# Conditioned Mamba scan, linear attention and FiLM output over two chunks

A Trainium2 kernel in raw Bass, and a series of changes to it. Each change is traced through the code, then its result is given.

The kernel handles 1024 tokens in two chunks of 512 columns, and each chunk runs 16 scan steps, so the main loops count 32 steps. For each step the tensor engine spreads one B row into `b_ps` and one C row into `c_ps`. The scalar engine writes `decay` and copies `b_ps` into `b_bc`, and GpSimd forms `drive`. The vector engine scans into `state` and weighs the result into `hc`, which the tensor engine adds up in `y_ps`. Rings of two or three slots and counting semaphores order the engines, while the projections and the attention of the chunks are placed in front of, between and behind the steps and share the banks `w0`, `w1` and `w2`.

## The inputs

The reference program's inputs, by name, type and shape:

~~~text
x: float32 [32, 32, 128]
cond_2048: float32 [32, 256]
mask_BxS_ik0: int32 [32, 32]
L0_cond_ln_g: float32 [128]
L0_cond_ln_b: float32 [128]
L0_cond_ada_w: float32 [384, 256]
L0_cond_ada_b: float32 [384]
L0_cond_in_proj_w: float32 [512, 128]
L0_cond_conv_w: float32 [256, 4]
L0_cond_conv_b: float32 [256]
L0_cond_x_proj_w: float32 [96, 256]
L0_cond_dt_proj_w: float32 [256, 64]
L0_cond_dt_proj_b: float32 [256]
L0_cond_A_log: float32 [256, 16]
L0_cond_D_param: float32 [256]
L0_cond_out_proj_w: float32 [128, 256]
L1_cond_norm_scale: float32 [128]
L1_cond_norm_bias: float32 [128]
L1_cond_Wq: float32 [128, 128]
L1_cond_bq: float32 [128]
L1_cond_Wk: float32 [128, 128]
L1_cond_bk: float32 [128]
L1_cond_Wv: float32 [128, 128]
L1_cond_bv: float32 [128]
L1_cond_film_emb_W: float32 [256, 256]
L1_cond_film_emb_b: float32 [256]
L1_cond_film_norm_scale: float32 [128]
L1_cond_film_norm_bias: float32 [128]
L1_cond_film_out_W: float32 [128, 128]
L1_cond_film_out_b: float32 [128]
~~~

## The kernel

This version passes the check below. Parts that the changes do not touch are left out, as marked.

~~~python
import concourse.bass as bass
from concourse import mybir
from contextlib import ExitStack
B, S, D = 32, 32, 128
DI, N, R, CONV = 256, 16, 64, 4
HEAD = 8
E = 256
EPS = 1e-5
P = 128
HALVES = DI // P
CHUNKS = 2
CB_ = B // CHUNKS
CT = CB_ * S
TILES = CT // P
TB = P // S
KC = E // P
PARTS = 3
BCR = 2 * N
MASKED = -1e30
PACK_ADA = [("cond", KC * B), ("ada_w", KC * 3 * D), ("ada_b", 3), ("ln_g", 1), ("ln_b", 1)]
PACK_SSM = [("ident", P), ("in_w", 2 * DI), ("conv_w", HALVES * CONV), ("conv_b", HALVES), ("xp_dt", HALVES * R),
            ("xp_bc", HALVES * PARTS * BCR), ("dt_w", DI), ("dt_b", HALVES), ("a_log", HALVES * N),
            ("d_skip", HALVES), ("sel_seed", BCR)]
PACK_ATT = [("out_w", HALVES * D), ("norm_s", 1), ("norm_b", 1), ("wq", D), ("wk", D), ("wv", D),
            ("film_w", KC * 2 * D), ("film_b", 2), ("fnorm_s", 1), ("fnorm_b", 1), ("fo_w", D), ("heads", D)]
def columns(pack):
    at, out = 0, {}
    for name, width in pack:
        out[name] = (at, at + width)
        at += width
    return out, at
def mamba_attention_kernel(nc, x, pack_ada, pack_ssm, pack_att, rows, key_rows, mask_row, mask_tok, film_ob, out):
    fp32, bf16, i32 = mybir.dt.float32, mybir.dt.bfloat16, mybir.dt.int32
    ALU, ACT, AX = mybir.AluOpType, mybir.ActivationFunctionType, mybir.AxisListType
    with ExitStack() as ctx:
        def sb(name, shape, dt=fp32):
            return ctx.enter_context(nc.sbuf_tensor(name, shape, dt))
        def pb(name, shape):
            return ctx.enter_context(nc.psum_tensor(name, shape, fp32))
        def sem(name):
            return ctx.enter_context(nc.semaphore(name))
# ... lines 42 to 54 left out
        def ada(name):
            return ada_sb[:, at_ada[name][0]:at_ada[name][1]]
        def ssm(name):
            return ssm_sb[:, at_ssm[name][0]:at_ssm[name][1]]
        def att(name):
            return att_sb[:, at_att[name][0]:at_att[name][1]]
# ... lines 61 to 94 left out
        def per_chunk(name, shape, dt=fp32):
            return [sb(f"{name}{c}", shape, dt) for c in range(CHUNKS)]
        def shared(name, shape, dt=fp32):
            return [sb(name, shape, dt)] * CHUNKS
        def norm_buffers(name, per_chunk):
            return {"stats": per_chunk(name + "_stats", [P, TILES, 6]), "mv": per_chunk(name + "_mv", [P, TILES, 2]),
                    "var": per_chunk(name + "_var", [P, TILES]), "rstd": per_chunk(name + "_rstd", [P, TILES]),
                    "hat": per_chunk(name + "_hat", [P, TILES, D])}
# ... lines 103 to 112 left out
        g = shared("g", [P, HALVES, CT])
        x1 = shared("x1", [P, TILES, D])
        x1b = shared("x1b", [P, TILES, D])
        x1n = shared("x1n", [P, CT])
        k_max = shared("k_max", [P, CB_])
        k_exp = shared("k_exp", [P, CT])
        k_sum = shared("k_sum", [P, CB_])
        k_den = shared("k_den", [P, CB_])
        k_inv = shared("k_inv", [P, CB_])
        k_soft = shared("k_soft", [P, CT])
        q_max = shared("q_max", [P, TILES * D // HEAD])
        q_exp = shared("q_exp", [P, TILES * D])
        q_sum = shared("q_sum", [P, TILES * D // HEAD])
        q_inv = shared("q_inv", [P, TILES * D // HEAD])
        v_sb = shared("v_sb", [P, TILES, D])
        q_cm = shared("q_cm", [P, CT])
        k_big = sb("k_big", [P, TILES, TB, D])
        kv = sb("kv", [P, TILES, TB, D])
        y1 = shared("y1", [P, TILES, D])
        fh = shared("fh", [P, CT])
        res = per_chunk("res", [P, TILES, D])
        RD, RB, RH, RC = 3, 2, 2, 3
        decay = sb("decay", [P, RD, HALVES, CT])
        b_bc = sb("b_bc", [P, RB, CT])
        drive = sb("drive", [P, RD, HALVES, CT])
        state = sb("state", [P, RH, HALVES, CT])
        hc = sb("hc", [P, RC, HALVES, CT])
        y_ps = [pb(f"y_ps{h}", [P, CT]) for h in range(HALVES)]
        c_ps = [pb(f"c_ps{i}", [P, CT]) for i in range(2)]
        b_ps = pb("b_ps", [P, CT])
        w0, w1, w2 = (pb(f"w{i}", [P, CT]) for i in range(3))
        x_in = [sem(f"x_in{c}") for c in range(CHUNKS)]
        ada_in, ssm_in, att_in, row_in, mask_in, out_done = (
            sem(n) for n in ("ada_in", "ssm_in", "att_in", "row_in", "mask_in", "out_done"))
        names = """cleared const_gp cond_ready ada_mm ada_biased ln_tmp_ready ln_affine gate_spread gate_mm gate_ready film_mm
            film_biased film_affine a_exp_ready a_ready mask_ready
            stat0 aggr0 var0 rstd0 hat0 hat0_T xg_ready xn_ready xz_mm conv_first conv_tap u_ready z_ready
            bc_mm bc_top bc_rest_ready bc_mid bc_ready dtr_mm dtr_ready dt_mm sp_read sp_exp_ready sp_ready dt_ready
            dtu_ready b_mm b_copied drive_ready decay_ready scan_done c_mm hc_ready y_mm
            g_ready proj_mm gated_ready x1_ready x1b_ready stat1 aggr1 var1 rstd1 hat1 hat1_T x1n_ready
            k_mm k_max_ready k_sub_ready k_exp_ready k_sum_ready k_den_ready k_inv_ready k_soft_ready
            q_mm q_max_ready q_sub_ready q_exp_ready q_sum_ready q_inv_ready v_mm v_ready
            q_T q_cm_ready k_T k_big_ready kv_mm kv_ready y1_mm y1_ready
            stat2 aggr2 var2 rstd2 hat2 hat2_T fm_ready fh_ready fs_ready fo_mm res_ready""".split()
        s = {name: sem(name) for name in names}
        def batches(ap):
            return ap.rearrange("p (b t) -> p b t", t=S)
        def over_steps(ap):
            return ap.unsqueeze(2).broadcast_to([P, CB_, S])
        def over_head(ap):
            return ap.unsqueeze(2).broadcast_to([P, TILES * D // HEAD, HEAD])
        def in_heads(ap):
            return ap.rearrange("p (g e) -> p g e", e=HEAD)
        def mine(c):
            return slice(c * CB_, (c + 1) * CB_)
        def tiled(ap):
            return ap.rearrange("p (t e) -> p t e", e=D)
        block = ctx.enter_context(nc.Block())
        @block.sync
        def _(sync):
            x_v = x.rearrange("(n p) d -> p n d", p=P)
            sync.dma_start(x_sb[:, 0:TILES, :], x_v[:, 0:TILES, :]).then_inc(x_in[0], 16)
            sync.dma_start(ssm_sb[:, :], pack_ssm).then_inc(ssm_in, 16)
            sync.dma_start(x_sb[:, TILES:, :], x_v[:, TILES:, :]).then_inc(x_in[1], 16)
            sync.dma_start(mask_row_i[:, :], mask_row).then_inc(mask_in, 16)
            sync.dma_start(mask_tok_i[:, :], mask_tok).then_inc(mask_in, 16)
            out_v = out.rearrange("(n p) d -> p n d", p=P)
            for c in range(CHUNKS):
                sync.wait_ge(s["res_ready"], c + 1)
                sync.dma_start(out_v[:, c * TILES:(c + 1) * TILES, :], res[c][:, :, :]).then_inc(out_done, 16)
            sync.wait_ge(out_done, 16 * CHUNKS)
        @block.gpsimd
        def _(gp):
            tt, ts = nc.gpsimd.tensor_tensor, nc.gpsimd.tensor_scalar
            def rstd(k, buf, c):
                gp.wait_ge(s[f"var{k}"], c + 1)
                if k == 0 and c == 0:
                    gp.wait_ge(s["cleared"], 4)
                tt(buf["rstd"][c][:, :], buf["var"][c][:, :], half_neg[:, :], ALU.pow).then_inc(s[f"rstd{k}"], 1)
            def scan_step(i):
                c = i // N
                if i % N == 0:
                    gp.wait_ge(s["dtu_ready"], c + 1)
                gp.wait_ge(s["b_copied"], i + 1)
                if i >= RD:
                    gp.wait_ge(s["scan_done"], i - RD + 1)
                tt(drive[:, i % RD, :, :], dtu[c][:, :, :],
                   b_bc[:, i % RB, :].unsqueeze(1).broadcast_to([P, HALVES, CT]), ALU.mult).then_inc(s["drive_ready"], 1)
            nc.gpsimd.memset(half_neg[:, :], -0.5).then_inc(s["cleared"], 1)
            nc.gpsimd.memset(decay[:, :, :, :].rearrange("p r h (b t) -> p (r h b) t", t=S)[:, :, 0:1], 0.0)\
# ... lines 203 to 212 left out
            for h in range(HALVES):
                ts(diag_d[:, h, :], ident, d_skip[:, h:h + 1], 0.0, ALU.mult, ALU.add).then_inc(s["const_gp"], 1)
            def late_sums(c):
                gp.wait_ge(s["x1_ready"], c + 1)
                gp.wait_ge(row_in, 48)
                tt(x1b[c][:, :, :], x1[c][:, :, :], film_ob_bc[:, :].unsqueeze(1).broadcast_to([P, TILES, D]),
                   ALU.add).then_inc(s["x1b_ready"], 1)
            def soft_keys(c):
                gp.wait_ge(s["k_inv_ready"], c + 1)
                tt(batches(k_soft[c][:, :]), batches(k_exp[c][:, :]), over_steps(k_inv[c][:, :]), ALU.mult)\
                    .then_inc(s["k_soft_ready"], 1)
# ... lines 224 to 241 left out
        def _(act):
            A = nc.scalar.activation
# ... lines 244 to 247 left out
            def conv_start(c):
                for h, bank in enumerate((w1, w2)):
                    act.wait_ge(s["xz_mm"], 4 * c + h + 1)
                    A(u[c][:, h, :], bank[:, :], ACT.Identity, bias=conv_b[:, h:h + 1],
                      scale=conv_w[:, h, CONV - 1:CONV]).then_inc(s["conv_first"], 1)
            def silus(c):
                for h in range(HALVES):
                    act.wait_ge(s["conv_tap"], HALVES * (CONV - 1) * c + HALVES * (CONV - 2) + h + 1)
                    A(u[c][:, h, :], u[c][:, h, :], ACT.Silu).then_inc(s["u_ready"], 1)
                for h, bank in enumerate((w0, w1)):
                    act.wait_ge(s["xz_mm"], 4 * c + 2 + h + 1)
                    A(z_s[c][:, h, :], bank[:, :], ACT.Silu).then_inc(s["z_ready"], 1)
            def project(c):
                act.wait_ge(s["bc_mm"], c + 1)
                A(bc_parts[c][:, :], w2[0:PARTS * BCR, :], ACT.Copy).then_inc(s["bc_top"], 1)
                act.wait_ge(s["dtr_mm"], c + 1)
                A(dt_r[c][:, :], w0[0:R, :], ACT.Copy).then_inc(s["dtr_ready"], 1)
            def softplus(c):
                nc.scalar.preload_act_table_set("natural_log_exp_and_others")
                for h, bank in enumerate((w1, w2)):
                    act.wait_ge(s["dt_mm"], HALVES * c + h + 1)
                    A(sp[c][:, h, :], bank[:, :], ACT.Abs, bias=dt_b[:, h:h + 1]).then_inc(s["sp_read"], 1)
                    A(dt[c][:, h, :], bank[:, :], ACT.Relu, bias=dt_b[:, h:h + 1]).then_inc(s["sp_read"], 1)
                act.wait_ge(s["sp_read"], 2 * HALVES * (c + 1))
                A(sp[c][:, :, :], sp[c][:, :, :], ACT.Exp, scale=-1.0).then_inc(s["sp_exp_ready"], 1)
                act.wait_ge(s["sp_exp_ready"], c + 1)
                A(sp[c][:, :, :], sp[c][:, :, :], ACT.Ln, bias=1.0).then_inc(s["sp_ready"], 1)
            def scan_step(i):
# ... lines 276 to 280 left out
                if i >= RD:
                    act.wait_ge(s["scan_done"], i - RD + 1)
                for h in range(HALVES):
                    A(batches(decay[:, i % RD, h, :])[:, :, 1:S], batches(dt[c][:, h, :])[:, :, 1:S], ACT.Exp,
                      scale=a_neg[:, h * N + n:h * N + n + 1]).then_inc(s["decay_ready"], 1)
                act.wait_ge(s["b_mm"], i + 1)
                if i >= RB:
                    act.wait_ge(s["drive_ready"], i - RB + 1)
                A(b_bc[:, i % RB, :], b_ps[:, :], ACT.Copy).then_inc(s["b_copied"], 1)
            def x1_affine(c):
                act.wait_ge(s["hat1_T"], c + 1)
                if c == 0:
                    act.wait_ge(att_in, 16)
                A(x1n[c][:, :], w1[:, :], ACT.Identity, bias=att("norm_b"), scale=att("norm_s"))\
                    .then_inc(s["x1n_ready"], 1)
            def values(c):
                act.wait_ge(s["v_mm"], c + 1)
                for t in range(TILES):
                    A(v_sb[c][:, t, :], tiled(w1[:, :])[:, t, :], ACT.Copy, scale=valid[:, c * TILES + t:c * TILES + t + 1])\
                        .then_inc(s["v_ready"], 1)
            def soft_exps(c):
                act.wait_ge(s["k_sub_ready"], c + 1)
                A(k_exp[c][:, :], k_exp[c][:, :], ACT.Exp).then_inc(s["k_exp_ready"], 1)
                act.wait_ge(s["q_sub_ready"], c + 1)
                A(q_exp[c][:, :], q_exp[c][:, :], ACT.Exp).then_inc(s["q_exp_ready"], 1)
            def turned(c):
                act.wait_ge(s["q_T"], c + 1)
                A(q_cm[c][:, :], w0[:, :], ACT.Copy).then_inc(s["q_cm_ready"], 1)
                act.wait_ge(s["k_T"], c + 1)
                act.wait_ge(s["cleared"], 4)
                if c:
                    act.wait_ge(s["kv_mm"], TILES * c)
                for j in range(TB):
                    A(k_big[j * S:(j + 1) * S, :, j, :], tiled(w2[j * S:(j + 1) * S, :]), ACT.Copy)\
                        .then_inc(s["k_big_ready"], 1)
            def film_silu(c):
                act.wait_ge(s["fh_ready"], c + 1)
                A(fh[c][:, :], fh[c][:, :], ACT.Silu).then_inc(s["fs_ready"], 1)
# ... lines 319 to 352 left out
        def _(dve):
            V = nc.vector
            def norm_stats(k, buf, c, src):
                for t in range(TILES):
                    V.bn_stats(buf["stats"][c][:, t, :], src(t)).then_inc(s[f"stat{k}"], 1)
                dve.wait_ge(s[f"stat{k}"], TILES * (c + 1))
                for t in range(TILES):
                    V.bn_aggr(buf["mv"][c][:, t, :], buf["stats"][c][:, t, :]).then_inc(s[f"aggr{k}"], 1)
                dve.wait_ge(s[f"aggr{k}"], TILES * (c + 1))
                V.tensor_scalar(buf["var"][c][:, :], buf["mv"][c][:, :, 1:2].rearrange("p t o -> p (t o)"), EPS, None,
                                ALU.add).then_inc(s[f"var{k}"], 1)
            def normalise(k, buf, c, src):
                dve.wait_ge(s[f"rstd{k}"], c + 1)
                for t in range(TILES):
                    V.tensor_scalar(buf["hat"][c][:, t, :], src(t), buf["mv"][c][:, t, 0:1], buf["rstd"][c][:, t:t + 1],
                                    ALU.subtract, ALU.mult).then_inc(s[f"hat{k}"], 1)
            def x_tile(c):
                return lambda t: x_sb[:, c * TILES + t, :]
            def adaptive(c):
                dve.wait_ge(s["hat0_T"], c + 1)
                V.tensor_tensor(batches(xn[c][:, :]), batches(w0[:, :]), over_steps(ln_mul[:, mine(c)]), ALU.mult)\
                    .then_inc(s["xg_ready"], 1)
                dve.wait_ge(s["xg_ready"], c + 1)
                V.tensor_tensor(batches(xn[c][:, :]), batches(xn[c][:, :]), over_steps(ln_add[:, mine(c)]), ALU.add)\
                    .then_inc(s["xn_ready"], 1)
            def conv_taps(c):
                for back in range(1, CONV):
                    for h, bank in enumerate((w1, w2)):
                        if back == 1:
                            dve.wait_ge(s["conv_first"], HALVES * c + h + 1)
                        else:
                            dve.wait_ge(s["conv_tap"], HALVES * ((CONV - 1) * c + back - 2) + h + 1)
                        V.scalar_tensor_tensor(
                            out=batches(u[c][:, h, :])[:, :, back:S], in0=batches(bank[:, :])[:, :, 0:S - back],
                            scalar=conv_w[:, h, CONV - 1 - back:CONV - back],
                            in1=batches(u[c][:, h, :])[:, :, back:S], op0=ALU.mult, op1=ALU.add)\
                            .then_inc(s["conv_tap"], 1)
            def split_bc(c):
                dve.wait_ge(s["bc_top"], c + 1)
                V.tensor_tensor(bc_rest[c][:, :], w2[0:PARTS * BCR, :], bc_parts[c][:, :], ALU.subtract)\
                    .then_inc(s["bc_rest_ready"], 1)
                dve.wait_ge(s["bc_rest_ready"], c + 1)
                for part in range(1, PARTS):
                    r = slice(part * BCR, (part + 1) * BCR)
                    V.tensor_copy(bc_parts[c][r, :], bc_rest[c][r, :]).then_inc(s["bc_mid"], 1)
                dve.wait_ge(s["bc_mid"], 2 * (c + 1))
                V.tensor_tensor(bc_parts[c][r, :], bc_rest[c][r, :], bc_parts[c][r, :], ALU.subtract)\
                    .then_inc(s["bc_ready"], 1)
            def steps(c):
                dve.wait_ge(s["sp_ready"], c + 1)
                V.tensor_tensor(dt[c][:, :, :], sp[c][:, :, :], dt[c][:, :, :], ALU.add).then_inc(s["dt_ready"], 1)
                dve.wait_ge(s["dt_ready"], c + 1)
                dve.wait_ge(s["u_ready"], HALVES * (c + 1))
                V.tensor_tensor(dtu[c][:, :, :], dt[c][:, :, :], u[c][:, :, :], ALU.mult).then_inc(s["dtu_ready"], 1)
            def scan(i):
                if i >= 0:
                    dve.wait_ge(s["decay_ready"], HALVES * (i + 1))
                    dve.wait_ge(s["drive_ready"], i + 1)
                    V.tensor_tensor_scan(state[:, i % RH, :, :].rearrange("p h t -> p (h t)"),
                                         decay[:, i % RD, :, :].rearrange("p h t -> p (h t)"),
                                         drive[:, i % RD, :, :].rearrange("p h t -> p (h t)"),
                                         0.0, ALU.mult, ALU.add).then_inc(s["scan_done"], 1)
            def weigh(i):
                dve.wait_ge(s["scan_done"], i + 1)
                dve.wait_ge(s["c_mm"], i + 1)
                if i >= RC:
                    dve.wait_ge(s["y_mm"], i - RC + 1)
                V.tensor_tensor(hc[:, i % RC, :, :], state[:, i % RH, :, :],
                                c_ps[i % 2][:, :].unsqueeze(1).broadcast_to([P, HALVES, CT]), ALU.mult)\
                    .then_inc(s["hc_ready"], 1)
            def gate_z(c):
                dve.wait_ge(s["y_mm"], N * (c + 1))
                dve.wait_ge(s["z_ready"], HALVES * (c + 1))
                for h in range(HALVES):
                    V.tensor_tensor(g[c][:, h, :], y_ps[h][:, :], z_s[c][:, h, :], ALU.mult).then_inc(s["g_ready"], 1)
            def residual(c):
                dve.wait_ge(s["proj_mm"], c + 1)
                dve.wait_ge(s["gate_ready"], 2)
                V.tensor_tensor(x1[c][:, :, :], tiled(w0[:, :]), gate_tok[:, c * TILES:(c + 1) * TILES, :], ALU.mult)\
                    .then_inc(s["gated_ready"], 1)
                dve.wait_ge(s["gated_ready"], c + 1)
                V.tensor_tensor(x1[c][:, :, :], x1[c][:, :, :], x_sb[:, c * TILES:(c + 1) * TILES, :], ALU.add)\
                    .then_inc(s["x1_ready"], 1)
                dve.wait_ge(s["x1_ready"], c + 1)
                norm_stats(1, ln1, c, lambda t: x1[c][:, t, :])
            def keys(c):
                dve.wait_ge(s["k_mm"], c + 1)
                V.tensor_reduce(k_max[c][:, :], batches(w2[:, :]), op=ALU.max, axis=AX.X).then_inc(s["k_max_ready"], 1)
                dve.wait_ge(s["k_max_ready"], c + 1)
                V.tensor_tensor(batches(k_exp[c][:, :]), batches(w2[:, :]), over_steps(k_max[c][:, :]), ALU.subtract)\
                    .then_inc(s["k_sub_ready"], 1)
            def queries(c):
                dve.wait_ge(s["q_mm"], c + 1)
                V.tensor_reduce(q_max[c][:, :], in_heads(w0[:, :]), op=ALU.max, axis=AX.X).then_inc(s["q_max_ready"], 1)
                dve.wait_ge(s["q_max_ready"], c + 1)
                V.tensor_tensor(in_heads(q_exp[c][:, :]), in_heads(w0[:, :]), over_head(q_max[c][:, :]), ALU.subtract)\
                    .then_inc(s["q_sub_ready"], 1)
            def key_sums(c):
                dve.wait_ge(s["k_exp_ready"], c + 1)
                V.tensor_reduce(k_sum[c][:, :], batches(k_exp[c][:, :]), op=ALU.add, axis=AX.X).then_inc(s["k_sum_ready"], 1)
                dve.wait_ge(s["k_sum_ready"], c + 1)
                V.scalar_tensor_tensor(out=k_den[c][:, :], in0=k_max[c][:, :], scalar=MASKED / 2, in1=k_sum[c][:, :],
                                       op0=ALU.is_ge, op1=ALU.mult).then_inc(s["k_den_ready"], 1)
                dve.wait_ge(s["k_den_ready"], c + 1)
                V.reciprocal(k_inv[c][:, :], k_den[c][:, :]).then_inc(s["k_inv_ready"], 1)
            def query_sums(c):
                dve.wait_ge(s["q_exp_ready"], c + 1)
                V.tensor_reduce(q_sum[c][:, :], in_heads(q_exp[c][:, :]), op=ALU.add, axis=AX.X)\
                    .then_inc(s["q_sum_ready"], 1)
                dve.wait_ge(s["q_sum_ready"], c + 1)
                V.reciprocal(q_inv[c][:, :], q_sum[c][:, :]).then_inc(s["q_inv_ready"], 1)
            def head_blocks(c, tiles):
                if c:
                    dve.wait_ge(s["y1_mm"], c)
                for t in tiles:
                    bank = (w1, w2, w0, w1)[t]
                    dve.wait_ge(s["kv_mm"], TILES * c + t + 1)
                    V.tensor_tensor(kv[:, t, :, :], tiled(bank[:, :]), heads.unsqueeze(1).broadcast_to([P, TB, D]),
                                    ALU.mult).then_inc(s["kv_ready"], 1)
            def attended(c):
                dve.wait_ge(s["y1_mm"], c + 1)
                dve.wait_ge(s["q_inv_ready"], c + 1)
                V.tensor_tensor(in_heads(y1[c][:, :, :].rearrange("p t e -> p (t e)")), in_heads(w2[:, :]),
                                over_head(q_inv[c][:, :]), ALU.mult).then_inc(s["y1_ready"], 1)
                dve.wait_ge(s["y1_ready"], c + 1)
                norm_stats(2, ln2, c, lambda t: y1[c][:, t, :])
            def film(c):
                dve.wait_ge(s["hat2_T"], c + 1)
                V.tensor_tensor(batches(fh[c][:, :]), batches(w0[:, :]), over_steps(film_mul[:, mine(c)]), ALU.mult)\
                    .then_inc(s["fm_ready"], 1)
                dve.wait_ge(s["fm_ready"], c + 1)
                V.tensor_tensor(batches(fh[c][:, :]), batches(fh[c][:, :]), over_steps(film_add[:, mine(c)]), ALU.add)\
                    .then_inc(s["fh_ready"], 1)
            def finish(c):
                dve.wait_ge(s["fo_mm"], c + 1)
                dve.wait_ge(s["x1b_ready"], c + 1)
                V.tensor_tensor(res[c][:, :, :], tiled(w1[:, :]), x1b[c][:, :, :], ALU.add).then_inc(s["res_ready"], 1)
            dve.wait_ge(x_in[0], 16)
            norm_stats(0, ln0, 0, x_tile(0))
            dve.wait_ge(s["ada_mm"], 1)
            V.tensor_tensor(adas[:, :, :], w1[:, 0:3 * B].rearrange("p (m b) -> p m b", b=B),
                            ada("ada_b").unsqueeze(2).broadcast_to([P, 3, B]), ALU.add).then_inc(s["ada_biased"], 1)
            dve.wait_ge(s["ada_biased"], 1)
            V.tensor_scalar(ln_mul[:, :], adas[:, 1, :], 1.0, ada("ln_g"), ALU.add, ALU.mult).then_inc(s["ln_affine"], 1)
            V.tensor_scalar(ln_tmp[:, :], adas[:, 1, :], 1.0, ada("ln_b"), ALU.add, ALU.mult).then_inc(s["ln_tmp_ready"], 1)
            dve.wait_ge(s["ln_tmp_ready"], 1)
            V.tensor_tensor(ln_add[:, :], ln_tmp[:, :], adas[:, 0, :], ALU.add).then_inc(s["ln_affine"], 1)
            normalise(0, ln0, 0, x_tile(0))
            dve.wait_ge(s["ln_affine"], 2)
# ... lines 502 to 504 left out
            dve.wait_ge(s["a_exp_ready"], 1)
            V.tensor_scalar(a_neg[:, :], a_exp[:, :], -1.0, None, ALU.mult).then_inc(s["a_ready"], 1)
            steps(0)
            def second_constants():
# ... lines 509 to 511 left out
                V.tensor_tensor(films[:, :, :], w0[:, 0:2 * B].rearrange("p (m b) -> p m b", b=B),
                                att("film_b").unsqueeze(2).broadcast_to([P, 2, B]), ALU.add).then_inc(s["film_biased"], 1)
                dve.wait_ge(s["film_biased"], 1)
                V.tensor_scalar(film_mul[:, :], films[:, 0, :], 1.0, att("fnorm_s"), ALU.add, ALU.mult)\
# ... lines 516 to 518 left out
                dve.wait_ge(s["film_affine"], 2)
                V.tensor_tensor(film_add[:, :], film_tmp[:, :], films[:, 1, :], ALU.add).then_inc(s["film_affine"], 1)
                dve.wait_ge(mask_in, 32)
                dve.wait_ge(s["cleared"], 3)
                V.tensor_scalar(key_rhs[0:1, :], mask_row_i[:, :], 1.0, MASKED, ALU.is_equal, ALU.mult)\
                    .then_inc(s["mask_ready"], 1)
                V.tensor_scalar(valid[:, :], mask_tok_i[:, :], 1.0, None, ALU.not_equal).then_inc(s["mask_ready"], 1)
            def gates(c, bank):
                dve.wait_ge(s["gate_mm"], c + 1)
                V.tensor_copy(gate_tok[:, c * TILES:(c + 1) * TILES, :], tiled(bank[:, :])).then_inc(s["gate_ready"], 1)
            for i in range(CHUNKS * N):
                c, n = i // N, i % N
# ... lines 531 to 589 left out
        def _(pe):
            mm = nc.tensor.matmul
            def turn(bank, src, done):
                for t in range(TILES):
                    last = nc.tensor.transpose(bank[:, t * P:(t + 1) * P], src(t), ident)
                last.then_inc(done, 1)
            def in_proj(c):
                pe.wait_ge(s["hat0"], TILES * (c + 1))
                if c:
                    pe.wait_ge(s["dtr_ready"], c)
                turn(w0, lambda t: ln0["hat"][c][:, t, :], s["hat0_T"])
            def in_proj_xz(c):
                pe.wait_ge(s["xn_ready"], c + 1)
                if c:
                    pe.wait_ge(s["sp_read"], 2 * HALVES * c)
                for m, bank in enumerate((w1, w2, w0)):
                    mm(bank[:, :], in_w[:, m, :], xn[c][:, :], start=True, stop=True).then_inc(s["xz_mm"], 1)
            def in_proj_last(c):
                pe.wait_ge(s["conv_tap"], HALVES * (CONV - 1) * (c + 1))
                mm(w1[:, :], in_w[:, 3, :], xn[c][:, :], start=True, stop=True).then_inc(s["xz_mm"], 1)
            def x_proj(c):
                pe.wait_ge(s["u_ready"], HALVES * (c + 1))
                for h in range(HALVES):
                    last = mm(w2[0:PARTS * BCR, :], xp_bc[:, h, :], u[c][:, h, :], start=(h == 0), stop=(h == HALVES - 1))
                last.then_inc(s["bc_mm"], 1)
                pe.wait_ge(s["z_ready"], HALVES * (c + 1))
                for h in range(HALVES):
                    last = mm(w0[0:R, :], xp_dt[:, h, :], u[c][:, h, :], start=(h == 0), stop=(h == HALVES - 1))
                last.then_inc(s["dtr_mm"], 1)
            def dt_proj(c):
                pe.wait_ge(s["dtr_ready"], c + 1)
                mm(w1[:, :], dt_w[:, 0, :], dt_r[c][:, :], start=True, stop=True).then_inc(s["dt_mm"], 1)
                pe.wait_ge(s["bc_rest_ready"], c + 1)
                mm(w2[:, :], dt_w[:, 1, :], dt_r[c][:, :], start=True, stop=True).then_inc(s["dt_mm"], 1)
            def spread(i):
                c, n = i // N, i % N
                if n == 0:
                    pe.wait_ge(s["bc_ready"], c + 1)
                if i == 0:
                    pe.wait_ge(s["const_gp"], 1)
                if i >= 1:
                    pe.wait_ge(s["b_copied"], i)
                mm(b_ps[:, :], sel[:, n, :], bc_parts[c][:, :], start=True, stop=True).then_inc(s["b_mm"], 1)
                if i >= 2:
                    pe.wait_ge(s["hc_ready"], i - 1)
                mm(c_ps[i % 2][:, :], sel[:, N + n, :], bc_parts[c][:, :], start=True, stop=True).then_inc(s["c_mm"], 1)
            def skip_term(c):
                pe.wait_ge(s["const_gp"], 1 + HALVES)
                if c:
                    pe.wait_ge(s["g_ready"], HALVES * c)
                for h in range(HALVES):
                    mm(y_ps[h][:, :], diag_d[:, h, :], u[c][:, h, :], start=True, stop=False)
            def sum_states(i):
                n = i % N
                pe.wait_ge(s["hc_ready"], i + 1)
                for h in range(HALVES):
                    last = mm(y_ps[h][:, :], ident, hc[:, i % RC, h, :], start=False, stop=(n == N - 1))
                last.then_inc(s["y_mm"], 1)
            def out_proj(c):
                pe.wait_ge(s["g_ready"], HALVES * (c + 1))
                if c == 0:
                    pe.wait_ge(s["film_biased"], 1)
                    pe.wait_ge(att_in, 16)
                else:
                    pe.wait_ge(s["fm_ready"], c)
                for t in range(TILES):
                    for h in range(HALVES):
                        last = mm(w0[:, t * D:(t + 1) * D], g[c][:, h, t * P:(t + 1) * P], out_w[:, h, :],
                                  start=(h == 0), stop=(h == HALVES - 1))
                last.then_inc(s["proj_mm"], 1)
            def turn_x1(c):
                pe.wait_ge(s["hat1"], TILES * (c + 1))
                if c == 0:
                    pe.wait_ge(s["gate_ready"], 1)
                else:
                    pe.wait_ge(s["res_ready"], c)
                turn(w1, lambda t: ln1["hat"][c][:, t, :], s["hat1_T"])
            def qkv(c):
                pe.wait_ge(s["x1n_ready"], c + 1)
# ... lines 669 to 671 left out
                    pe.wait_ge(s["gate_ready"], 2)
                else:
                    pe.wait_ge(s["y1_ready"], c)
                mm(w2[:, :], key_lhs[:, :], key_rhs[:, c * CT:(c + 1) * CT], start=True, stop=False)
                mm(w2[:, :], att("wk"), x1n[c][:, :], start=False, stop=True).then_inc(s["k_mm"], 1)
                pe.wait_ge(s["gated_ready"], c + 1)
                for bank, bias, weight, done in ((w0, bq_row, "wq", "q_mm"), (w1, bv_row, "wv", "v_mm")):
                    for t in range(TILES):
                        o = bank[:, t * D:(t + 1) * D]
                        mm(o, ones_row, bias, start=True, stop=False)
                        last = mm(o, x1n[c][:, t * P:(t + 1) * P], att(weight), start=False, stop=True)
                    last.then_inc(s[done], 1)
            def turn_qk(c):
                pe.wait_ge(s["q_exp_ready"], c + 1)
                turn(w0, lambda t: q_exp[c][:, t * P:(t + 1) * P], s["q_T"])
                pe.wait_ge(s["k_soft_ready"], c + 1)
                turn(w2, lambda t: k_soft[c][:, t * P:(t + 1) * P], s["k_T"])
            def key_values(c, tiles):
                pe.wait_ge(s["v_ready"], TILES * (c + 1))
                pe.wait_ge(s["k_big_ready"], TB * (c + 1))
                pe.wait_ge(s["q_cm_ready"], c + 1)
                for t in tiles:
                    bank = (w1, w2, w0, w1)[t]
                    if t == 3:
                        pe.wait_ge(s["kv_ready"], TILES * c + 1)
                    mm(bank[:, :], v_sb[c][:, t, :], k_big[:, t, :, :].rearrange("p j e -> p (j e)"),
                       start=True, stop=True).then_inc(s["kv_mm"], 1)
            def attend(c):
                for t in range(TILES):
                    pe.wait_ge(s["kv_ready"], TILES * c + max(t + 1, 2))
                    for j in range(TB):
                        last = mm(w2[j * S:(j + 1) * S, t * D:(t + 1) * D],
                                  q_cm[c][:, (t * TB + j) * S:(t * TB + j + 1) * S], kv[:, t, j, :],
                                  start=True, stop=True, tile_position=(0, j * S))
                last.then_inc(s["y1_mm"], 1)
            def turn_y(c):
                pe.wait_ge(s["hat2"], TILES * (c + 1))
                turn(w0, lambda t: ln2["hat"][c][:, t, :], s["hat2_T"])
            def film_out(c):
                pe.wait_ge(s["fs_ready"], c + 1)
                for t in range(TILES):
                    last = mm(w1[:, t * D:(t + 1) * D], fh[c][:, t * P:(t + 1) * P], att("fo_w"), start=True, stop=True)
                last.then_inc(s["fo_mm"], 1)
            def film_factors():
                pe.wait_ge(att_in, 16)
                pe.wait_ge(s["dtr_ready"], 2)
                for m in range(2):
                    for k in range(KC):
                        last = mm(w0[:, m * B:(m + 1) * B], film_w[:, k, m * D:(m + 1) * D], cond_s[:, k, :],
                                  start=(k == 0), stop=(k == KC - 1))
                last.then_inc(s["film_mm"], 1)
            def turn_gate():
                pe.wait_ge(s["gate_spread"], 1)
                pe.wait_ge(s["sp_read"], 2 * HALVES * CHUNKS)
                for c, bank in enumerate((w1, w2)):
                    turn(bank, lambda t: gate_x[:, c * CT + t * P:c * CT + (t + 1) * P], s["gate_mm"])
            pe.wait_ge(ada_in, 16)
            pe.wait_ge(s["cond_ready"], 1)
            for m in range(3):
                for k in range(KC):
                    last = mm(w1[:, m * B:(m + 1) * B], ada_w[:, k, m * D:(m + 1) * D], cond_s[:, k, :],
                              start=(k == 0), stop=(k == KC - 1))
            last.then_inc(s["ada_mm"], 1)
            pe.wait_ge(ssm_in, 16)
            in_proj(0)
            pe.wait_ge(s["ada_biased"], 1)
            in_proj_xz(0)
            in_proj_last(0)
            x_proj(0)
            dt_proj(0)
            for i in range(CHUNKS * N):
                c, n = i // N, i % N
                spread(i)
                if n == 0:
                    if c:
                        sum_states(i - 1)
                    skip_term(c)
                else:
                    sum_states(i - 1)
                if c == 0 and n == 2:
                    in_proj(1)
                if c == 0 and n == 3:
                    in_proj_xz(1)
                if c == 0 and n == 5:
                    in_proj_last(1)
                if c == 0 and n == 7:
                    x_proj(1)
                if c == 0 and n == 9:
                    dt_proj(1)
                if c == 0 and n == 12:
                    film_factors()
                    turn_gate()
                if c == 1 and n == 1:
                    out_proj(0)
                if c == 1 and n == 3:
                    turn_x1(0)
                if c == 1 and n == 4:
                    qkv(0)
                if c == 1 and n == 7:
                    turn_qk(0)
                if c == 1 and n == 8:
                    key_values(0, (0, 1, 2))
                if c == 1 and n == 9:
                    key_values(0, (3,))
                if c == 1 and n == 11:
                    attend(0)
                if c == 1 and n == 13:
                    turn_y(0)
                if c == 1 and n == 15:
                    film_out(0)
            sum_states(CHUNKS * N - 1)
            out_proj(1)
            turn_x1(1)
            qkv(1)
            turn_qk(1)
            key_values(1, range(TILES))
            attend(1)
            turn_y(1)
            film_out(1)
def kernel(**inputs):
    import numpy as np
    import concourse.bacc as bacc
    from concourse.bass_utils import run_bass_kernel_spmd
    w = {name: np.ascontiguousarray(a) for name, a in inputs.items()}
    def slices(a):
        return np.ascontiguousarray(a.reshape(-1, P, a.shape[-1]).transpose(1, 0, 2)).reshape(P, -1)
    def column(a):
        return slices(a.reshape(-1, 1))
    def high(a):
        return np.concatenate([a, np.zeros((P - a.shape[0], a.shape[1]), a.dtype)])
    eye = np.eye(P, dtype=np.float32)
    xp = w["L0_cond_x_proj_w"].T
# ... lines 804 to 819 left out
    def pack(names):
        return np.ascontiguousarray(np.concatenate([parts[name] for name, _ in names], axis=1))
# ... lines 822 to 831 left out
    args = [nc.dram_tensor(f"in_{n}_dram", a.shape, mybir.dt.from_np(a.dtype), kind="ExternalInput").ap()
            for n, a in feeds.items()]
    out = nc.dram_tensor("out_0_dram", (B * S, D), mybir.dt.float32, kind="ExternalOutput").ap()
# ... lines 835 to 838 left out
~~~

## The check

Each version is built for the chip and then run in the instruction-level simulator with its race detector on. The run must end, and the outputs must be finite and agree with the reference within bounds. A version can fail by a data race (a PSUM bank conflict among them), a semaphore race, a deadlock, NaN or inf, wrong values, a read of memory that it has not written, or a refusal by the build. The simulator fills memory that was never written with NaN and refuses most reads of bytes that still belong to an earlier tile.

## Change 1, to the kernel above

~~~diff
--- before.py
+++ after.py
@@ -690,8 +690,7 @@
                 pe.wait_ge(s["v_ready"], TILES * (c + 1))
                 pe.wait_ge(s["k_big_ready"], TB * (c + 1))
                 pe.wait_ge(s["q_cm_ready"], c + 1)
-                for t in tiles:
-                    bank = (w1, w2, w0, w1)[t]
+                for t, bank in enumerate((w1, w2, w0, w1)):
                     if t == 3:
                         pe.wait_ge(s["kv_ready"], TILES * c + 1)
                     mm(bank[:, :], v_sb[c][:, t, :], k_big[:, t, :, :].rearrange("p j e -> p (j e)"),
@@ -736,9 +735,7 @@
             in_proj(0)
             pe.wait_ge(s["ada_biased"], 1)
             in_proj_xz(0)
-            in_proj_last(0)
             x_proj(0)
-            dt_proj(0)
             for i in range(CHUNKS * N):
                 c, n = i // N, i % N
                 spread(i)
~~~

The change makes `key_values` loop over all four tiles and banks on every call, whatever `tiles` holds, and drops the `in_proj_last(0)` and `dt_proj(0)` calls before the main loop. Two things are to be checked: whether `kv_mm` and banks `w0`, `w1`, `w2` stay in step with `head_blocks` across every `key_values` call, and whether `xz_mm` and `dt_mm` still reach the counts that `silus` and `softplus` await.

`key_values` is called with `(0, 1, 2)`, with `(3,)` and with `range(TILES)`. Looping over all four banks, each call holds 4 increments of `kv_mm`. The first two calls hold 8 increments while `c` is 0, and the waits of `head_blocks` for chunk 1 are on 5 to 8. This is a fault, but the calls stand in and behind the main loop.

In front of the loop, `in_proj_xz(0)` adds 3 to `xz_mm`, and the fourth increment stood in `in_proj_last(0)`. In `silus(0)` the second gate half waits for `4 * c + 2 + h + 1`, which is 4, before it raises `z_ready` to 2. `x_proj(0)` waits for `z_ready` 2. The next `xz_mm` increments are in `in_proj_xz(1)`, behind that wait on the same queue.

The scalar queue has 3 and needs 4; the tensor queue has 1 and needs 2. `dt_mm` would also lack two increments, but the tensor queue stops before any of them.

Verdict: it deadlocks.

Result: the version deadlocked.

~~~text
DeadlockException: Deadlock detected!
simulate(): machine quiescent with 31 timeline(s) still parked — deadlock:
  core 0 I-1017: parked on DeviceAcquire { device: Engine { engine: PE, component: WAIT_STAGE }, role: OTHER, parts: DeviceParts { mask: 65535, mode: 0 } }
  core 0 I-1017: parked on SemWait { wait: SyncWait { sync_type: semaphore, id: 136, ant_name: Some("z_ready"), wait_mode: sem_ge_imm, wait_value: Some(2), wait_reg: None }, receive_overhead_ns: 29 }
  core 0 I-1018: parked on DeviceAcquire { device: Engine { engine: PE, component: WAIT_STAGE }, role: OTHER, parts: DeviceParts { mask: 65535, mode: 0 } }
  core 0 I-1020: parked on DeviceAcquire { device: Engine { engine: PE, component: WAIT_STAGE }, role: OTHER, parts: DeviceParts { mask: 65535, mode: 0 } }
[cut]
~~~

## Change 2, to the kernel above

~~~diff
--- before.py
+++ after.py
@@ -630,6 +630,8 @@
                 if i >= 1:
                     pe.wait_ge(s["b_copied"], i)
                 mm(b_ps[:, :], sel[:, n, :], bc_parts[c][:, :], start=True, stop=True).then_inc(s["b_mm"], 1)
+            def spread_c(i):
+                c, n = i // N, i % N
                 if i >= 2:
                     pe.wait_ge(s["hc_ready"], i - 1)
                 mm(c_ps[i % 2][:, :], sel[:, N + n, :], bc_parts[c][:, :], start=True, stop=True).then_inc(s["c_mm"], 1)
~~~

The change inserts a `def spread_c(i)` line into the body of `spread`, so that the `c_ps` half becomes a function of its own, and leaves the calls in the main loop as they were. Two things are to be checked: whether `b_ps` is still rewritten only after `b_copied` shows the previous row read, and whether `c_ps` is written and `c_mm` incremented for every step that `weigh` awaits.

`spread` keeps its first half. From step 1 on it waits for `b_copied` to reach `i`, then writes `b_ps` and adds 1 to `b_mm`. The scalar queue raises `b_copied` to `i` with the copy of row `i - 1`, so each rewrite of the bank follows the read of the row before.

The line `def spread_c(i):` stands at the indentation of `def spread(i):`, so it ends `spread`. The matmul into `c_ps[i % 2]`, the one place that increments `c_mm`, now lies in a function. The main loop still calls `spread(i)`, and no line calls `spread_c`. `c_mm` stays 0 for all 32 steps.

`weigh(0)` waits for `c_mm` to reach 1, so the vector queue stops there and `hc_ready` stays 0. The tensor queue passes `spread(0)`, `skip_term(0)` and `spread(1)`, then stops in `sum_states(0)`, which needs `hc_ready` 1. `b_mm` stands at 2, short of the 3 that the scalar queue's step 2 needs. No queue holds an instruction that would raise `c_mm`.

Verdict: it deadlocks.

Result: the version deadlocked.

~~~text
DeadlockException: Deadlock detected!
simulate(): machine quiescent with 29 timeline(s) still parked — deadlock:
  Core 0: DVE is stuck at 
~~~

## Change 3, to the kernel above

This one passes the check and is taken as given; a later change starts from it.

~~~diff
--- before.py
+++ after.py
@@ -405,13 +405,14 @@
                 dve.wait_ge(s["u_ready"], HALVES * (c + 1))
                 V.tensor_tensor(dtu[c][:, :, :], dt[c][:, :, :], u[c][:, :, :], ALU.mult).then_inc(s["dtu_ready"], 1)
             def scan(i):
-                if i >= 0:
-                    dve.wait_ge(s["decay_ready"], HALVES * (i + 1))
-                    dve.wait_ge(s["drive_ready"], i + 1)
-                    V.tensor_tensor_scan(state[:, i % RH, :, :].rearrange("p h t -> p (h t)"),
-                                         decay[:, i % RD, :, :].rearrange("p h t -> p (h t)"),
-                                         drive[:, i % RD, :, :].rearrange("p h t -> p (h t)"),
-                                         0.0, ALU.mult, ALU.add).then_inc(s["scan_done"], 1)
+                dve.wait_ge(s["decay_ready"], HALVES * (i + 1))
+                dve.wait_ge(s["drive_ready"], i + 1)
+                if i >= RH:
+                    dve.wait_ge(s["hc_ready"], i - RH + 1)
+                V.tensor_tensor_scan(state[:, i % RH, :, :].rearrange("p h t -> p (h t)"),
+                                     decay[:, i % RD, :, :].rearrange("p h t -> p (h t)"),
+                                     drive[:, i % RD, :, :].rearrange("p h t -> p (h t)"),
+                                     0.0, ALU.mult, ALU.add).then_inc(s["scan_done"], 1)
             def weigh(i):
                 dve.wait_ge(s["scan_done"], i + 1)
                 dve.wait_ge(s["c_mm"], i + 1)
~~~

## Change 4, on top of change 3

This one passes the check and is taken as given; later changes start from it.

~~~diff
--- before.py
+++ after.py
@@ -131,7 +131,8 @@
         y1 = shared("y1", [P, TILES, D])
         fh = shared("fh", [P, CT])
         res = per_chunk("res", [P, TILES, D])
-        RD, RB, RH, RC = 3, 2, 2, 3
+        RD, RB, RH, RC = 3, 3, 3, 3
+        AHEAD = 2
         decay = sb("decay", [P, RD, HALVES, CT])
         b_bc = sb("b_bc", [P, RB, CT])
         drive = sb("drive", [P, RD, HALVES, CT])
@@ -622,7 +623,7 @@
                 mm(w1[:, :], dt_w[:, 0, :], dt_r[c][:, :], start=True, stop=True).then_inc(s["dt_mm"], 1)
                 pe.wait_ge(s["bc_rest_ready"], c + 1)
                 mm(w2[:, :], dt_w[:, 1, :], dt_r[c][:, :], start=True, stop=True).then_inc(s["dt_mm"], 1)
-            def spread(i):
+            def spread_b(i):
                 c, n = i // N, i % N
                 if n == 0:
                     pe.wait_ge(s["bc_ready"], c + 1)
@@ -631,6 +632,8 @@
                 if i >= 1:
                     pe.wait_ge(s["b_copied"], i)
                 mm(b_ps[:, :], sel[:, n, :], bc_parts[c][:, :], start=True, stop=True).then_inc(s["b_mm"], 1)
+            def spread_c(i):
+                c, n = i // N, i % N
                 if i >= 2:
                     pe.wait_ge(s["hc_ready"], i - 1)
                 mm(c_ps[i % 2][:, :], sel[:, N + n, :], bc_parts[c][:, :], start=True, stop=True).then_inc(s["c_mm"], 1)
@@ -740,9 +743,13 @@
             in_proj_last(0)
             x_proj(0)
             dt_proj(0)
+            for i in range(AHEAD):
+                spread_b(i)
+            spread_c(0)
             for i in range(CHUNKS * N):
                 c, n = i // N, i % N
-                spread(i)
+                if i + 1 < CHUNKS * N:
+                    spread_c(i + 1)
                 if n == 0:
                     if c:
                         sum_states(i - 1)
@@ -780,6 +787,8 @@
                     turn_y(0)
                 if c == 1 and n == 15:
                     film_out(0)
+                if i + AHEAD < CHUNKS * N:
+                    spread_b(i + AHEAD)
             sum_states(CHUNKS * N - 1)
             out_proj(1)
             turn_x1(1)
~~~

## Change 5, on top of change 4

~~~diff
--- before.py
+++ after.py
@@ -406,14 +406,13 @@
                 dve.wait_ge(s["u_ready"], HALVES * (c + 1))
                 V.tensor_tensor(dtu[c][:, :, :], dt[c][:, :, :], u[c][:, :, :], ALU.mult).then_inc(s["dtu_ready"], 1)
             def scan(i):
-                dve.wait_ge(s["decay_ready"], HALVES * (i + 1))
-                dve.wait_ge(s["drive_ready"], i + 1)
-                if i >= RH:
-                    dve.wait_ge(s["hc_ready"], i - RH + 1)
-                V.tensor_tensor_scan(state[:, i % RH, :, :].rearrange("p h t -> p (h t)"),
-                                     decay[:, i % RD, :, :].rearrange("p h t -> p (h t)"),
-                                     drive[:, i % RD, :, :].rearrange("p h t -> p (h t)"),
-                                     0.0, ALU.mult, ALU.add).then_inc(s["scan_done"], 1)
+                if i >= 0:
+                    dve.wait_ge(s["decay_ready"], HALVES * (i + 1))
+                    dve.wait_ge(s["drive_ready"], i + 1)
+                    V.tensor_tensor_scan(state[:, i % RH, :, :].rearrange("p h t -> p (h t)"),
+                                         decay[:, i % RD, :, :].rearrange("p h t -> p (h t)"),
+                                         drive[:, i % RD, :, :].rearrange("p h t -> p (h t)"),
+                                         0.0, ALU.mult, ALU.add).then_inc(s["scan_done"], 1)
             def weigh(i):
                 dve.wait_ge(s["scan_done"], i + 1)
                 dve.wait_ge(s["c_mm"], i + 1)
~~~

The change takes the `hc_ready` wait out of `scan` and puts its body back under `if i >= 0`, with `RH` still 3. Two things are to be checked: whether the waits on `decay_ready` and `drive_ready` still cover the slots that every `scan(i)` reads, and whether `weigh(i - RH)` has read its slot of `state` before `scan(i)` writes that slot, with no `hc_ready` wait in `scan`.

`decay` and `drive` have `RD` = 3 slots. For step `i` the scalar queue adds 2 to `decay_ready`, one per half, and GpSimd adds 1 to `drive_ready`. `scan(i)` waits for `HALVES * (i + 1)` and `i + 1`, so both halves and the drive of its own step are written. From step 3 on both producers wait for `scan_done` `i - RD + 1` before they reuse a slot. The guard is true from step 0 on.

With `RH` = 3, `scan(i)` overwrites the slot of `state` that `weigh(i - 3)` read, and that call raises `hc_ready` to `i - 2`. `drive_ready` `i + 1` follows `b_copied` `i + 1`, which follows `b_mm` `i + 1`, raised by `spread_b(i)`. `spread_b` runs once per step. From step 2 on it closes iteration `i - 2`, and from step 3 on it stands there behind `sum_states(i - 3)`, whose wait is `hc_ready` `i - 2`. For `scan(3)` that is `sum_states(0)` waiting for 1, the count of `weigh(0)`. The read therefore reaches the write through four queues' semaphores, and the removed wait repeated this order.

Verdict: it passes the check.

Result: the version passed the check.
